# A change to a kernel

A Trainium2 kernel in raw Bass. Each change is traced through the code before it is run; then its result is given, and at the end why.

## The inputs

From the reference program:

~~~python
kernel_name = 'mk_recurrent_d1_jaxref_r2_9a3359'
_drawn_inputs = setup_inputs
def setup_inputs(seed: int=0):
    np.random.seed(seed)
    _w = jnp.asarray
    def _L0_attn_setup():
        import jax, jax.numpy as jnp
        import numpy as np
        D_MODEL = 512
        N_HEADS = 16
        D_K = D_MODEL // N_HEADS
        WINDOW = 256
        NEG_INF = -1e+30
        key = jax.random.key(seed)
        ks = jax.random.split(key, 9)
        d = D_MODEL
        scale = 0.02
        return {'x': jax.random.normal(ks[0], (1, 1024, d), dtype=jnp.float32), 'Wq': jax.random.normal(ks[1], (d, d), dtype=jnp.float32) * scale, 'bq': jax.random.normal(ks[2], (d,), dtype=jnp.float32) * scale, 'Wk': jax.random.normal(ks[3], (d, d), dtype=jnp.float32) * scale, 'bk': jax.random.normal(ks[4], (d,), dtype=jnp.float32) * scale, 'Wv': jax.random.normal(ks[5], (d, d), dtype=jnp.float32) * scale, 'bv': jax.random.normal(ks[6], (d,), dtype=jnp.float32) * scale, 'Wo': jax.random.normal(ks[7], (d, d), dtype=jnp.float32) * scale, 'bo': jax.random.normal(ks[8], (d,), dtype=jnp.float32) * scale}
    _L0_attn_in = _L0_attn_setup()
    def _L0_ffn_setup():
        import jax, jax.numpy as jnp
        import numpy as np
        MAX_VAL = 100.0
        key = jax.random.key(seed)
        k1, k2, k3 = jax.random.split(key, 3)
        B, S, D_IN, D_OUT = (4, 4096, 512, 512)
        x = jax.random.normal(k1, (B, S, D_IN), dtype=jnp.float32)
        weights = jax.random.normal(k2, (D_OUT, D_IN), dtype=jnp.float32)
        scale = jnp.ones((D_OUT,), dtype=jnp.float32)
        bias = jax.random.normal(k3, (D_OUT,), dtype=jnp.float32)
        return {'x': x, 'weights': weights, 'scale': scale, 'bias': bias}
    _L0_ffn_in = _L0_ffn_setup()
    _d = {'L0_attn_x': _L0_attn_in['x'], 'L0_attn_Wq': _L0_attn_in['Wq'], 'L0_attn_bq': _L0_attn_in['bq'], 'L0_attn_Wk': _L0_attn_in['Wk'], 'L0_attn_bk': _L0_attn_in['bk'], 'L0_attn_Wv': _L0_attn_in['Wv'], 'L0_attn_bv': _L0_attn_in['bv'], 'L0_attn_Wo': _L0_attn_in['Wo'], 'L0_attn_bo': _L0_attn_in['bo'], 'L0_ffn_weights': _L0_ffn_in['weights'], 'L0_ffn_scale': _L0_ffn_in['scale'], 'L0_ffn_bias': _L0_ffn_in['bias']}
    _x0 = _d['L0_attn_x']
    _d['L0_attn_x'] = jax.random.normal(jax.random.fold_in(jax.random.key(seed), 1), (8, 1024, 512), dtype=_x0.dtype)
    del _x0
    return _d
def setup_inputs(seed=0):
    import zlib
    import numpy as np
    out = dict(_drawn_inputs(seed))
    spreads = {'L0_ffn_scale': (1.0, 0.2)}
    factors = {'L0_attn_bq': 22.212, 'L0_attn_bk': 64.0, 'L0_ffn_bias': 3.253}
    for name, (base, spread) in spreads.items():
        noise = np.random.default_rng([zlib.crc32(name.encode()), seed]).standard_normal(out[name].shape)
        drawn = base * np.exp(spread * noise) if base else spread * noise
        out[name] = jnp.asarray(drawn.astype(out[name].dtype))
    for name, factor in factors.items():
        out[name] = (out[name] * factor).astype(out[name].dtype)
    return out
~~~

## The kernel

This version passes the check below. Parts that the changes do not touch are left out, as marked.

~~~python
from contextlib import ExitStack
import numpy as np
import concourse.bass as bass
from concourse import mybir
P = 128
B, L, D = 8, 1024, 512
H, DK = 16, 32
NG = 4
NT = 8
NQS = 2
GN = B * NG
NU = GN * NQS
NTILE = B * NT
SW = 32.0
SQ = SW / (DK ** 0.5)
SS = 1.0 / (SW * SW)
# ... lines 17 to 20 left out
NSLOT = 6
# ... lines 22 to 24 left out
AX = mybir.AxisListType
F32 = mybir.dt.float32
F16 = mybir.dt.float16
# ... lines 28 to 83 stand in the diff
        _heads = max(h for h in (1, 2, 4) if h * _w <= 512)
        T_FIRST[_n, _kb] = len(T_TILES)
        T_TILES += [(_n, _kb, _w, range(j, j + _heads)) for j in range(0, 4, _heads)]
        T_LAST[_n, _kb] = len(T_TILES) - 1
CHUNKS.sort(key=lambda c: c[0])
BATCHES.sort(key=lambda c: c[0])
C_AT, B_AT = [c[0] for c in CHUNKS], [c[0] for c in BATCHES]
C_TILES, S_TILES = [c[1] for c in CHUNKS], [c[1] for c in BATCHES]
for _i, _c in enumerate(C_TILES):
    C_LAST[_c[0]] = _i
# ... lines 94 to 107 stand in the diff
ADD_V = [i for i in RING if T_TILES[i][0] in ADDED and by_vector(T_TILES[i][1])]
RING_AT = {i: k for k, i in enumerate(RING)}
ADD_P_AT = {i: k for k, i in enumerate(ADD_P)}
ADD_V_AT = {i: k for k, i in enumerate(ADD_V)}
ADDS_P, ADDS_V = [0] * NU, [0] * NU
for _i in ADD_P:
    ADDS_P[T_TILES[_i][0]] += 1
for _i in ADD_V:
    ADDS_V[T_TILES[_i][0]] += 1
def adds_p(n):
    return sum(ADDS_P[:n + 1])
def adds_v(n):
    return sum(ADDS_V[:n + 1])
def units(n):
    return 12 * (n // 2) + 4 * (n % 2)
SL = len(T_TILES) // GN
def at_c(i):
    return C_AT[i]
# ... lines 126 to 132 stand in the diff
    return at_t(T_LAST[n, kb | 1]) + TM["pv"][n % NQS * 2 + kb // 2] + 0.01 * (kb & 1)
def at_sums(n):
    if n == NU - 1:
        return at_pv(n, 7) + 1.17
# ... lines 137 to 177 left out
def past(kind, a, b=0):
    return at(kind, a, b) + LEN[kind]
# ... lines 180 to 183 left out
BANK, BEFORE = {}, {}
_until, _user = [-999.0] * 4, [None] * 4
for _t, _u in USES:
    _k = min(range(4), key=lambda k: _until[k])
# ... lines 188 to 194 left out
    for _k in _ks:
# ... lines 196 to 209 left out
    x0 = at("x", b, 4 * h)
# ... lines 211 to 213 left out
def in_time(*strands):
    heads = [[next(s, None), s] for s in strands]
    while True:
        now = min((h[0] for h in heads if h[0] is not None), default=None)
        if now is None:
            return
        for h in heads:
            if h[0] == now:
                h[0] = next(h[1], None)
                break
def in_order(*strands):
    heads = [[next(s, None), s] for s in strands]
# ... lines 226 to 233 left out
    def wait_ge(self, sem, value):
        if value > self.met.get(id(sem), 0):
            self.met[id(sem)] = value
            self.eng.wait_ge(sem, value)
def build(nc, x, wqT, wkT, wvT, woT, wfT, bqk_in, bvc_in, bo_in, fsc, fbi, idf, mqk, msk, zrow, out):
    ctx = ExitStack()
    with ctx:
# ... lines 241 to 254 left out
        V = sb("V", [P, NSLOT, NT, P], F32)
        acc = sb("acc", [P, 4, 512], F32)
# ... lines 257 to 268 left out
        ones = sb("ones", [P, DK], F32)
# ... lines 270 to 274 left out
        mv = sb("mv", [P, 4, 2], F32)
        rs = sb("rs", [P, 3, 4], F32)
        ab = sb("ab", [P, 2, 2, 4], F32)
        mx = sb("mx", [P, 2, 2, 16], F32)
        a16 = sb("a16", [P, 2, 32], F16)
# ... lines 280 to 295 left out
        s_pl = [sm(f"s_pl{h}") for h in range(2)]
        s_cd = [sm(f"s_cd{i}") for i in range(2)]
        s_wh, s_wl, s_sg, s_b, s_k = sm("s_wh"), sm("s_wl"), sm("s_sg"), sm("s_b"), sm("s_k")
        s_bp, s_br = sm("s_bp"), sm("s_br")
        s_xt, s_qk, s_vp, s_fp, s_op, s_sm = sm("s_xt"), sm("s_qk"), sm("s_vp"), sm("s_fp"), sm("s_op"), sm("s_sm")
        s_hi, s_lo, s_xd = sm("s_hi"), sm("s_lo"), [sm(f"s_xd{i}") for i in range(2)]
        s_xh, s_xl, s_qh, s_ql, s_v = sm("s_xh"), sm("s_xl"), sm("s_qh"), sm("s_ql"), sm("s_v")
        s_y1, s_t1, s_rt = sm("s_y1"), sm("s_t1"), sm("s_rt")
        s_l0, s_l1, s_lz, s_lx, s_lv, s_lp, s_la, s_ln = sm("s_l0"), [sm(f"s_l1{i}") for i in range(2)], sm("s_lz"), sm("s_lx"), sm("s_lv"), sm("s_lp"), sm("s_la"), sm("s_ln")
        s_S, s_m3, s_m0, s_am, s_a16, s_aT = sm("s_S"), sm("s_m3"), sm("s_m0"), sm("s_am"), sm("s_a16"), sm("s_aT")
        s_C, s_mc, s_ac, s_e, s_rd, s_rq = sm("s_C"), sm("s_mc"), sm("s_ac"), sm("s_e"), [sm(f"s_rd{i}") for i in range(2)], [sm(f"s_rq{i}") for i in range(2)]
        s_T, s_p, s_ap, s_av, s_pv = sm("s_T"), sm("s_p"), sm("s_ap"), sm("s_av"), sm("s_pv")
# ... lines 308 to 321 left out
        def w_load(key, n):
            return s_w[key if key in "vo" else key + "%d" % min(n, 2)]
        def at_split(n):
# ... lines 325 to 331 stand in the diff
                s = (NG * b + g) % NSLOT
                n = min(NG - g, NSLOT - s)
                yield g, s, n
# ... lines 335 to 354 left out
        def gate(i):
# ... lines 356 to 358 left out
            return to[:, (GN - 1) % NSLOT, 512 + 256 * h:768 + 256 * h]
        def outputs_taken(n):
            return (s_or, (n + 1) // 2) if n % 2 else (s_on, n + 1)
# ... lines 362 to 368 stand in the diff
                return pS[:, use[2] % 2, :]
            return pJ[BANK[use]]
# ... lines 371 to 373 left out
        def bank_free(*use):
            if use[:2] == ("o", B - 1) and use[2] >= NT - 2:
                return s_m0, TAKEN[-1]
            old = BEFORE[use]
            if old is None:
                return s_id, 16
# ... lines 380 to 386 stand in the diff
        def s_banks_free(*use):
            for old in S_BEFORE[use]:
                if old is None:
# ... lines 390 to 400 left out
        def _(e):
            ln = Line(e)
            def product(kind, a, b, terms, sem):
                for n, (p, q) in enumerate(terms):
                    if n > 0 and n % 3 == 0:
                        yield at(kind, a, b) + LEN[kind] * n / len(terms)
                    ins = e.matmul(bank(kind, a, b)[:, :], p, q, start=n == 0, stop=n == len(terms) - 1)
                ins.then_inc(sem, 1)
            def transpose_x():
                for b in range(1):
                    for t in range(NT):
# ... lines 412 to 416 left out
                        for c in range(4):
                            ins = e.transpose(x_bank(i)[:, c * P:(c + 1) * P],
# ... lines 419 to 499 left out
            def project_last():
# ... lines 501 to 516 left out
                for t in range(NT // 2, NT):
                    ts = slice(t * P, (t + 1) * P)
                    out = bank("o", b, t)[:, :]
                    ln.wait_ge(s_oh, NU + (t - NT // 2) // 2)
                    e.matmul(out, Onh[:, n, ts], Wh["o"][:, g, :], start=False, stop=False)
                    e.matmul(out, Onh[:, n, ts], Wl["o"][:, g, :], start=False, stop=False)
                    ln.wait_ge(s_ol, NU + (t - NT // 2) // 2)
# ... lines 524 to 530 left out
            def row_sums():
                for n in ADDED:
                    yield at("sm", n)
                    ln.wait_ge(s_av, adds_v(n))
                    ln.wait_ge(s_ap, adds_p(n))
# ... lines 536 to 542 stand in the diff
                for i, (m, qi, width, heads) in enumerate(C_TILES):
                    yield at_c(i)
# ... lines 545 to 550 left out
                    for k, j in enumerate(heads):
                        c0, wide = k * width, width - P
                        if wide > 0:
                            e.matmul(to[:, c0:c0 + wide], q4[0:96, j, qc], k4[0:96, j, 0:wide], start=True, stop=True)
                        ins = e.matmul(to[:, c0 + wide:c0 + width], q4[:, j, qc], k4[:, j, qc], start=True, stop=True)
                    ins.then_inc(s_C, 1)
# ... lines 557 to 576 stand in the diff
                    ins.then_inc(s_S, 1)
            def scores_t():
                for i, (n, kb, width, heads) in enumerate(T_TILES):
                    yield at_t(i)
                    gn, qs = divmod(n, NQS)
# ... lines 582 to 586 left out
                    ln.wait_ge(*placed(gn, qs))
                    ln.wait_ge(*placed(gn, kb // 4))
                    for k, j in enumerate(heads):
                        to, q0 = k * width, 512 - width
                        ins = None
                        if kb >= 4 * qs:
                            ins = e.matmul(slot[:, to:to + P], k4[:, j, kc], q4[:, j, q0:q0 + P],
                                           start=True, stop=True)
                            to, q0 = to + P, q0 + P
                        if q0 < 512:
                            ins = e.matmul(slot[:, to:to + 512 - q0], k4[0:97, j, kc], q4[0:97, j, q0:512],
                                           start=True, stop=True)
                    ins.then_inc(s_T, 1)
            def outputs():
                for n in range(NU):
                    gn, qs = divmod(n, NQS)
                    s, b, nkb = gn % NSLOT, gn // NG, 4 * qs + 4
                    for kb in range(nkb):
                        yield at_pv(n, kb)
                        first, last = T_FIRST[n, kb], T_LAST[n, kb]
                        width, heads = T_TILES[first][2], len(T_TILES[first][3])
# ... lines 608 to 620 left out
        def _(e):
            ln = Line(e)
            def split_weights():
                for n, (key, i) in enumerate(w_pieces):
                    yield at_split(n)
                    ln.wait_ge(w_load(key, i), 16)
                    e.activation(w_part(Wh[key], key, i), w_part(w_stage[key], key, i), ACT.Copy,
                                 scale=SQ if key == "q" else SW).then_inc(s_wh, 1)
            def first_layer_norm():
                for i in range(0, NT, 2):
                    yield at_ln_first(i)[2]
                    ln.wait_ge(s_la, i + 2)
                    e.activation(x_tile(i), x_tile(i), ACT.Identity, scale=ab[:, i // 4, 0, i % 4:i % 4 + 1],
                                 bias=ab[:, i // 4, 1, i % 4:i % 4 + 1]).then_inc(s_ln, 1)
            def split_x():
                for k in range(NTILE - NT):
                    i = NT + k
                    yield at("x", *divmod(i, NT)) + TM["hl"][0]
                    ln.wait_ge(*row_done(i))
                    ln.wait_ge(s_xd[k % 2], 16 * (k // 2))
                    e.activation(HL[k % 2][:, 0, :], x_tile(i), ACT.Copy).then_inc(s_hi, 1)
            def take_xt():
                for b in range(1):
                    for t in range(NT):
                        yield past("x", b, t) + 0.16
                        i = b * NT + t
                        ln.wait_ge(s_xt, i + 1)
                        e.activation(xTh[b % 2][:, :, t * P:(t + 1) * P],
                                     x_bank(i).rearrange("p (c q) -> p c q", c=4),
                                     ACT.Copy).then_inc(s_xh, 1)
            def stage_qk():
                for gn in range(GN):
                    for o in range(4):
                        yield past("qk", gn, o) + TM["stage"][0]
                        which, half = o % 2, o // 2
                        cs = slice(half * 512, half * 512 + 512)
                        ln.wait_ge(s_qk, 4 * gn + o + 1)
# ... lines 658 to 663 stand in the diff
                                     bias=bqk[:, which, gn % NG:gn % NG + 1]).then_inc(s_qh, 1)
            def place_first():
                yield past("qk", 0, 1) + 2.26
                ln.wait_ge(s_qh, 2)
                ln.wait_ge(s_ql, 2)
                for r, parts in enumerate((slice(0, 3, 2), slice(1, 3), slice(0, 4, 3))):
                    for j in range(2, 4):
                        e.dma_start(QK[0][32 * r:32 * r + 32, :, 0, j, :],
                                    sg[32 * j:32 * j + 32, parts, 0:512]).then_inc(s_pl[0], 16)
            def store_v():
                for b in range(B):
                    for t in range(NT):
                        yield past("v", b, t) + TM["vst"][0]
                        ln.wait_ge(s_vp, b * NT + t + 1)
                        for g, s, n in v_parts(b):
# ... lines 679 to 684 stand in the diff
            def probabilities():
                for i, (n, kb, width, heads) in enumerate(T_TILES):
                    yield at_t(i) + TM["pr"][0]
                    cols = width * len(heads)
# ... lines 689 to 695 stand in the diff
                        ln.wait_ge(s_pv, units(n0) + kb0 + 1)
                        if i0 in ADD_P_AT:
                            ln.wait_ge(s_ap, ADD_P_AT[i0] + 1)
                        elif i0 in ADD_V_AT:
                            ln.wait_ge(s_av, ADD_V_AT[i0] + 1)
                    e.activation(probabilities_at(i), bank("t", i)[:, 0:cols], ACT.Exp, scale=SS).then_inc(s_p, 1)
            def sum_rows():
                for i, (n, qi, width, heads) in enumerate(C_TILES):
                    par = n // 2 % 2
                    c = slice(4 * heads[0] + qi, 4 * heads[-1] + qi + 1, 4)
                    yield at_c(i) + TM["ex"][0]
                    ln.wait_ge(s_mc, i + 1)
# ... lines 708 to 730 stand in the diff
                    ln.wait_ge(s_la, 6 + 2 * (i // 4))
                    e.activation(x_tile(i), x_tile(i), ACT.Identity, scale=ab[:, i // 4 % 2, 0, i % 4:i % 4 + 1],
                                 bias=ab[:, i // 4 % 2, 1, i % 4:i % 4 + 1]).then_inc(s_ln, 1)
            def take_outputs():
                for n in range(1, NU - 1, 2):
                    yield at_pv(n, 4 * (n % NQS) + 3) + TM["out"][1]
                    ln.wait_ge(s_pv, units(n + 1))
                    if n < 2:
                        ln.wait_ge(s_xt, NT)
                    ln.wait_ge(s_oh, n - 1)
                    ln.wait_ge(s_ol, n - 1)
                    e.activation(On[n % 2][:, :], pO[:, :], ACT.Copy).then_inc(s_or, 1)
            def high_outputs():
# ... lines 744 to 750 stand in the diff
                    e.activation(Onh[:, s, cs], On[n % 2][:, :], ACT.Copy).then_inc(s_oh, 1)
                for h in range(2):
                    yield END + 0.5 + 0.3 * h
                    ln.wait_ge(s_op, (GN - 1 - NSLOT) // NG * NT + 8)
                    ln.wait_ge(s_on, NU + h)
                    e.activation(last_half(Onh, h), On[1][:, 256 * h:256 * h + 256], ACT.Copy).then_inc(s_oh, 1)
            def gates():
                for i in range(NTILE):
# ... lines 759 to 762 left out
                    else:
                        ln.wait_ge(s_lo, NTILE - NT)
                        ln.wait_ge(s_f, i - NT + 1)
# ... lines 766 to 772 stand in the diff
            ln = Line(e)
            def constants():
                yield -110
                e.memset(ones[:, :], 1.0).then_inc(s_k, 1)
                e.memset(row32[:, :], SW).then_inc(s_k, 1)
                e.memset(a16[:, :, :], 0.0).then_inc(s_k, 1)
# ... lines 779 to 782 left out
            def split_weights():
                for n, (key, i) in enumerate(w_pieces):
                    yield at_split(n) + ((1.32, 0.03)[n] if n < 2 else 0.5)
                    ln.wait_ge(s_wh, n + 1)
                    e.scalar_tensor_tensor(w_part(Wl[key], key, i), w_part(w_stage[key], key, i),
                                           SQ if key == "q" else SW, w_part(Wh[key], key, i), ALU.mult,
                                           ALU.subtract).then_inc(s_wl, 1)
                yield 25
                src = w_stage["f"]
                ln.wait_ge(s_w["f"], 16)
                e.tensor_scalar(src, src, 0.0, 2.0, ALU.is_ge, ALU.mult).then_inc(s_sg, 1)
                ln.wait_ge(s_sg, 1)
                e.tensor_scalar(Wf[:, :, :], src, -1.0, None, ALU.add, saturate=False).then_inc(s_sg, 1)
# ... lines 796 to 851 left out
            def layer_norm():
                v, y, z = (rs[:, k, :] for k in range(3))
                for hb in range(2, 2 * B):
# ... lines 855 to 873 left out
                    e.tensor_scalar(y.bitcast(I32), z.bitcast(I32), -1.0, 1597463007.0, ALU.mult,
                                    ALU.add).then_inc(s_lv, 1)
            def split_x():
                for k in range(NTILE - NT):
                    i = NT + k
                    yield at("x", *divmod(i, NT)) + TM["hl"][1]
                    ln.wait_ge(s_hi, k + 1)
                    e.tensor_tensor(HL[k % 2][:, 1, :], x_tile(i), HL[k % 2][:, 0, :], ALU.subtract).then_inc(s_lo, 1)
            def take_xt():
                for b in range(1):
                    for t in range(NT):
                        yield past("x", b, t) + 0.53
                        i, ts = b * NT + t, slice(t * P, (t + 1) * P)
                        ln.wait_ge(s_xh, i + 1)
                        e.tensor_tensor(xTl[b % 2][:, :, ts], x_bank(i).rearrange("p (c q) -> p c q", c=4),
                                        xTh[b % 2][:, :, ts], ALU.subtract).then_inc(s_xl, 1)
            def stage_qk():
                for gn in range(GN):
                    for o in range(4):
                        yield past("qk", gn, o) + TM["stage"][1]
                        which, half = o % 2, o // 2
                        cs = slice(half * 512, half * 512 + 512)
                        ln.wait_ge(s_qh, 4 * gn + o + 1)
                        e.scalar_tensor_tensor(sg[:, 2 * which + 1, cs], bank("qk", gn, o)[:, :],
                                               bqk[:, which, gn % NG:gn % NG + 1], sg[:, 2 * which, cs], ALU.add,
                                               ALU.subtract).then_inc(s_ql, 1)
            def row_maxima():
# ... lines 901 to 908 stand in the diff
            def maxima():
# ... lines 910 to 922 stand in the diff
                    yield at_last(m) + TM["sh"][m % 2]
                    par = m % 2
                    if par:
# ... lines 926 to 933 stand in the diff
                    e.transpose(aT[:, par, :], a16[:, par, :]).then_inc(s_aT, 1)
            def additions():
# ... lines 936 to 942 stand in the diff
                    ln.wait_ge(s_pv, units(n) + 1)
                    e.tensor_tensor(a, a, PT[:, RING_AT[i] % NPT, 0:width * len(heads)].rearrange(
                        "p (j q) -> p j q", j=len(heads)), ALU.add).then_inc(s_av, 1)
            def normalise():
# ... lines 947 to 962 stand in the diff
                    e.transpose(R[:, :].rearrange("p (a c) -> p a c", c=32), rc[:, :].rearrange(
# ... lines 964 to 970 stand in the diff
                        ln.wait_ge(s_xt, NT)
                    ln.wait_ge(s_oh, n - 1)
# ... lines 973 to 975 left out
            def last_outputs():
                for h in range(2):
                    yield END + 0.3 * h
                    cs = slice(256 * h, 256 * h + 256)
                    ln.wait_ge(s_pv, units(NU))
                    ln.wait_ge(s_R, NU)
                    ln.wait_ge(s_ol, NU - 2)
                    e.tensor_tensor(On[1][:, cs], pO[:, cs], R[:, cs], ALU.mult).then_inc(s_on, 1)
                for h in range(2):
                    yield END + 1.0 + 0.3 * h
                    ln.wait_ge(s_oh, NU + h)
                    e.tensor_tensor(last_half(Onl, h), On[1][:, 256 * h:256 * h + 256], last_half(Onh, h),
                                    ALU.subtract).then_inc(s_ol, 1)
            def gates():
                for i in range(NTILE):
# ... lines 991 to 995 left out
                    e.tensor_tensor(Y[:, :], bank("f", b, t)[:, :], fsb[:, :], ALU.mult).then_inc(s_y1, 1)
# ... lines 997 to 1015 left out
        def _(e):
            ln = Line(e)
            def first_layer_norm():
                for i in range(1, NT, 2):
                    yield at_ln_first(i)[2]
                    ln.wait_ge(s_la, i + 1)
                    e.tensor_scalar(x_tile(i), x_tile(i), ab[:, i // 4, 0, i % 4:i % 4 + 1],
                                    ab[:, i // 4, 1, i % 4:i % 4 + 1], ALU.mult, ALU.add).then_inc(s_lz, 1)
            def layer_norm():
                v, y, z = (rs[:, k, :] for k in range(3))
                for hb in range(2, 2 * B):
                    n = 13 * (hb - 2)
                    par = hb % 2
                    yield at_ln(hb)[1] + 0.7
                    ln.wait_ge(s_lv, hb - 1)
                    for k in range(3):
# ... lines 1032 to 1036 left out
                        e.tensor_scalar(z, z, -0.5, 1.5, ALU.mult, ALU.add).then_inc(s_lp, 1)
# ... lines 1038 to 1043 left out
                    e.tensor_tensor(z, mv[:, :, 0], y, ALU.mult).then_inc(s_lp, 1)
                    e.tensor_scalar(ab[:, par, 0, :], y, 1.0, None, ALU.mult).then_inc(s_la, 1)
                    ln.wait_ge(s_lp, n + 1)
                    e.tensor_scalar(ab[:, par, 1, :], z, -1.0, None, ALU.mult).then_inc(s_la, 1)
            def additions():
# ... lines 1049 to 1055 stand in the diff
                    e.tensor_tensor(a, a, PT[:, RING_AT[i] % NPT, 0:width * len(heads)].rearrange(
                        "p (j q) -> p j q", j=len(heads)), ALU.add).then_inc(s_ap, 1)
            def normalise():
                for n in range(1, NU - 1, 2):
                    yield past("sm", n) + TM["out"][2]
                    ln.wait_ge(s_R, n + 1)
                    ln.wait_ge(*outputs_taken(n))
                    e.tensor_tensor(On[n % 2][:, :], On[n % 2][:, :], R[:, :], ALU.mult).then_inc(s_on, 1)
            def low_outputs():
# ... lines 1065 to 1071 stand in the diff
                for i in range(NTILE):
                    yield at_gate(i, 1)
                    ln.wait_ge(s_y1, i + 1)
                    e.tensor_tensor(Y[:, :], Y[:, :], fbb[:, :], ALU.add).then_inc(s_y2, 1)
                    ln.wait_ge(s_y2, i + 1)
                    e.tensor_scalar(Y[:, :], Y[:, :], MAXV, -MAXV, ALU.min, ALU.max).then_inc(s_y3, 1)
            def results():
                for i in range(NTILE):
# ... lines 1080 to 1087 left out
                    e.tensor_tensor(result(i), gate(i), rest(i), ALU.add).then_inc(s_f, 1)
            in_time(additions(), first_layer_norm(), layer_norm(), normalise(), low_outputs(), gates(), results())
        @block.sync
        def _(e):
# ... lines 1092 to 1134 left out
            def place_qk():
                for gn in range(GN):
                    for half in range(2):
# ... lines 1138 to 1143 left out
                        ln.wait_ge(s_qh, 4 * gn + 2 * half + 2)
                        ln.wait_ge(s_ql, 4 * gn + 2 * half + 2)
                        for r, parts in enumerate((slice(0, 3, 2), slice(1, 3), slice(0, 4, 3))):
# ... lines 1147 to 1153 stand in the diff
                for m in range(NU):
                    yield at_last(m) + TM["sh"][m % 2] + 0.8
                    gn, qs = divmod(m, NQS)
# ... lines 1157 to 1159 left out
                    ln.wait_ge(s_aT, m + 1)
                    row = QK[gn % 2][96:97, 0, qs, :, :].rearrange("p j (q w r) -> p w (j q) r", w=4, r=32)
                    for w in range(4):
                        e.dma_start(row[:, w], aT[32 * w:32 * w + 16, m % 2, :]).then_inc(s_cd[m % 2], 16)
            def move_sums():
                for n in ROW:
# ... lines 1166 to 1176 stand in the diff
            def reload_x():
                for i in range(NTILE - NT):
                    yield max(at("f", *divmod(i, NT)), past("o", *divmod(i - 2, NT)) + 3 if i > 1 else -99)
# ... lines 1180 to 1182 left out
            def last_x():
                yield at_t(T_FIRST[NU - 2, 0]) + 1
                ln.wait_ge(s_T, T_FIRST[NU - 2, 0])
                for i in range(NTILE - NT, NTILE):
                    e.dma_start(rest(i), x_view[i // NT, i % NT]).then_inc(s_rest, 16)
            def results():
                for i in range(NTILE):
                    yield past_o(i) + 2.5
                    if i in LAST_V:
                        ln.wait_ge(s_fv, LAST_V.index(i) + 1)
                    else:
                        ln.wait_ge(s_f, i + 1 - sum(j < i for j in LAST_V))
# ... lines 1195 to 1199 left out
def kernel(L0_attn_x, L0_attn_Wq, L0_attn_bq, L0_attn_Wk, L0_attn_bk, L0_attn_Wv, L0_attn_bv, L0_attn_Wo,
# ... lines 1201 to 1230 left out
    for name, a in named.items():
        arrays[f"in_{name}"] = a
        args.append(nc.dram_tensor(f"in_{name}", a.shape, mybir.dt.from_np(a.dtype), kind="ExternalInput").ap())
    out = nc.dram_tensor("out_0", (B, L, D), F32, kind="ExternalOutput").ap()
    build(nc, *args, out)
    res = run_bass_kernel_spmd(nc, [arrays], core_ids=[0])
    return res.results[0]["out_0"]
~~~

## The check

Each version is built for the chip and then run in the instruction-level simulator with its race detector on. The run must end, and the outputs must be finite and agree with the reference within bounds. A version can fail by a data race, a semaphore race, a deadlock, NaN or inf, wrong values, a read of memory that it has not written, or a refusal by the build. The simulator fills memory that was never written with NaN and refuses most reads of bytes that still belong to an earlier tile.

## Change 1, to the kernel above

~~~diff
--- before.py
+++ after.py
@@ -28,56 +28,60 @@
 F8 = mybir.dt.float8e4
 I32 = mybir.dt.int32
 TM = {
-    "s": ((23.47, 26.38, 14.67, 19.06, 27.78, 32.28, 35.58), (21.14, 23.45, 28.17, 18.39, 32.83, 30.39, 35.65), (20.26, 18.31, 23.42, 26.88, 35.88, 29.2, 34.54), (20.03, 17.99, 22.49, 26.9, 35.91, 33.81, 29.82)),
-    "s0": (21.82, 25.49, 11.96, 19.38, 27.24, 33.51, 35.53),
-    "c0": (0.69, 0.97),
-    "held": (1.13, 0.19, 1.16, 1.96, 2.01, 1.11, 1.53, 0.56),
-    "pv": (1.15, 1.45, 0.32, 1.43, 1.43, 3.49),
-    "x0": (1.88, -2.82, -1.29, -2.04, 9.11, 9.94, 6.0, 7.13),
-    "x": (-109.57, -108.5, -98.07, -86.65, -71.06, -69.03, -62.93, -50.69),
-    "qk0": (-82.23, -78.99, -64.41, -72.29),
-    "qk": ((-18.19, -15.63, -2.04, 2.7), (-20.54, -16.08, -4.6, -1.86), (-15.89, -14.91, -5.64, 4.62), (-16.61, -13.97, -2.28, 5.09)),
-    "v0": (-36.1, -29.88, -46.81, -20.63, 1.43, 3.42, 3.45, 10.86),
-    "v": (-77.03, -66.73, -58.78, -44.99, -39.48, -36.1, -29.69, -7.77),
-    "f9": (-87.14, -78.95, -76.18, -66.01, -55.87, -40.24, -34.03, -28.22),
-    "f": (-16.65, -9.39, -2.19, 11.21, 26.12, 36.5, 45.03, 46.85),
-    "o9": (-20.91, -12.08, -5.06, 0.01, -0.49, 0.43, 1.24, -16.95),
-    "o": (-3.66, 1.32, 16.28, 20.02, 31.54, 45.71, 47.93, 63.64),
-    "sm": (3.81, -1.21),
-    "gate": (-1.2, -0.68, 6.05, 3.78, 5.69),
-    "ln": ((-50.48, -31.74, -23.24, 38.64), (-77.34, 7.21, 6.71, 22.77), (-13.29, -0.06, -4.5, 6.8)),
-    "mx": (0.55, 0.01, -0.22),
-    "sh": (3.33, 1.77),
-    "c": ((0.78, 0.97), (-0.06, 1.16), (0.81, 0.94), (-1.1, 1.16)),
-    "ex": (0.45, 1.14),
-    "mv": (2.03,),
-    "stage": (-0.94, -0.03),
-    "hl": (-6.3, 0.01),
-    "pr": (-0.09,),
-    "add": (2.82, 4.38),
-    "nrm": (-0.49, 0.77, 0.09, -0.83),
-    "out": (1.73, 3.88, 2.46),
-    "hi": ((3.8, 6.15), (2.95, 8.3)),
-    "vst": (0.51,),
-    "res": (0.42, 1.37),
+    "s": ((18.0, 21.0, 24.0, 27.0, 30.0, 33.0, 36.0), (18.0, 21.0, 24.0, 27.0, 30.0, 33.0, 36.0), (18.0, 21.0, 24.0, 27.0, 30.0, 33.0, 36.0), (18.0, 21.0, 24.0, 27.0, 30.0, 33.0, 36.0)),
+    "s0": (18.0, 21.0, 24.0, 27.0, 30.0, 33.0, 36.0),
+    "e": ((-10.0, -8.0, -6.0), (8.0, 11.0, 14.0)),
+    "held": (0.82, 1.57, 1.44, 1.41, 0.5, 1.22, 1.5, 1.17),
+    "pv": (1.48, 1.49, 0.06, 1.45, 1.78, 2.47),
+    "x0": (0.68, 1.31, 1.3, -2.76, 9.02, 5.57, 6.61, 8.83),
+    "x": (-99.48, -93.46, -92.95, -79.46, -65.25, -65.54, -54.46, -51.24),
+    "qk0": (-82.07, -81.51, -72.68, -71.43),
+    "qk": ((-18.0, -14.0, -2.0, 4.0), (-18.0, -14.0, -2.0, 4.0), (-18.0, -14.0, -2.0, 4.0), (-18.0, -14.0, -2.0, 4.0)),
+    "v0": (-54.74, -33.75, -37.62, -22.04, -8.65, 0.53, 4.84, 6.54),
+    "v": (-78.34, -72.69, -60.39, -46.55, -44.49, -39.58, -27.73, -16.87),
+    "f9": (-86.99, -82.71, -74.11, -64.75, -49.8, -48.43, -31.75, -26.2),
+    "f": (-18.65, -16.2, -1.76, 4.83, 18.97, 25.92, 38.53, 47.38),
+    "o9": (-16.27, -14.4, -4.73, -8.0, 1.35, 1.58, -3.53, 4.81),
+    "o": (-6.33, 0.77, 17.02, 20.16, 34.8, 41.08, 43.3, 60.64),
+    "sm": (1.88, 0.01),
+    "gate": (-1.93, -0.63, 2.68, 4.45, 5.68),
+    "ln": ((-51.1, 1.09, -14.66, 13.29), (-86.18, 6.43, -4.97, 9.34), (-13.68, 1.61, -4.49, 6.14)),
+    "mx": (0.59, 0.71, 0.2),
+    "sh": (1.5, 2.61),
+    "c": ((0.0, 1.6), (0.0, 1.6), (0.0, 1.6), (0.0, 1.6)),
+    "ex": (1.0, 1.2),
+    "mv": (3.0,),
+    "stage": (-0.42, 0.3),
+    "hl": (-2.23, -1.5),
+    "pr": (0.06,),
+    "add": (2.82, 3.16),
+    "nrm": (0.41, 1.17, 0.2, 0.4),
+    "out": (0.7, 1.45, 1.13),
+    "hi": ((2.2, 4.28), (3.0, 2.95)),
+    "vst": (-0.3,),
+    "res": (0.41, 1.52),
 }
+EARLY = (0, 2)
+ADDED = [n for n in range(NU) if n % NQS or n in EARLY]
+ROW = [n for n in range(NU) if n not in ADDED]
+ADD_AT = {n: k for k, n in enumerate(ADDED)}
 CHUNKS, C_LAST = [], {}
 BATCHES, B_LAST = [], {}
 T_TILES, T_FIRST, T_LAST = [], {}, {}
 for _n in range(NU):
     _k = 0
-    if _n % NQS == 0:
+    if _n not in ADD_AT:
         for _qi in range(4):
             _w = (_qi + 1) * P
             _heads = max(h for h in (1, 2, 4) if h * _w <= 512)
             for _j in range(0, 4, _heads):
-                _c = TM["c"][_n // 2 % NG] if _n else TM["c0"]
+                _c = TM["c"][_n // 2 % NG]
                 CHUNKS.append((38 * (_n // 2 - 1) + _c[0] + _c[1] * _k, (_n, _qi, _w, range(_j, _j + _heads))))
                 _k += 1
     else:
-        for _part in range(2):
-            for _blocks in (((0, 128, 0), (1, 256, 128)), ((2, 384, 0),), ((3, 512, 0),)) if _part else tuple(((q, 512, 0),) for q in range(4)):
-                BATCHES.append((38 * (_n // 2 - 1) + (TM["s"][_n // 2 % NG] if _n > 1 else TM["s0"])[_k], (_n, _part, _blocks)))
+        for _part in range(_n % NQS + 1):
+            for _blocks in (((0, 128, 0), (1, 256, 128)), ((2, 384, 0),), ((3, 512, 0),)) if _part == _n % NQS else tuple(((q, 512, 0),) for q in range(4)):
+                BATCHES.append((38 * (_n // 2 - 1) + (TM["e"][_n // 2] if _n % NQS == 0 else TM["s"][_n // 2 % NG] if _n > 1 else TM["s0"])[_k], (_n, _part, _blocks)))
                 _k += 1
     for _kb in range(4 * (_n % NQS) + 4):
         _w = 512 - max(0, P * (_kb - 4 * (_n % NQS)))
@@ -94,14 +98,12 @@
 for _i, _c in enumerate(S_TILES):
     B_LAST[_c[0], _c[1]] = _i
 T_FIRST[NU, 0] = len(T_TILES)
-ROW = [n for n in range(NU) if n % NQS == 0]
-ADDED = [n for n in range(NU) if n % NQS]
 RING = [i for i, (n, kb, w, hs) in enumerate(T_TILES) if kb > 0 or n not in ADDED]
 TAKEN = [0]
 for _c in S_TILES:
     TAKEN.append(TAKEN[-1] + len(_c[2]))
 def last_batch(n):
-    return max(B_LAST[n, 0], B_LAST[n, 1])
+    return max(B_LAST[n, part] for part in range(n % NQS + 1))
 def by_vector(kb):
     return kb >= 6
 ADD_P = [i for i in RING if T_TILES[i][0] in ADDED and not by_vector(T_TILES[i][1])]
@@ -126,7 +128,7 @@
 def at_s(i):
     return B_AT[i]
 def at_last(n):
-    return at_s(last_batch(n)) if n % NQS else at_c(C_LAST[n])
+    return at_s(last_batch(n)) if n in ADD_AT else at_c(C_LAST[n])
 def at_t(i):
     return i + 0.3
 def at_pv(n, kb):
@@ -325,7 +327,11 @@
             key, i = w_pieces[n]
             return (FIRST + (-0.6, 2.32)[n] if n < 2 else -75.57 + 0.4 * n if n < 6 else -66.89 + 0.3 * n if n < 8 else -40 + n if n < 12 else 10 + 0.5 * n)
         def placed(gn, half):
-            return s_pl[half], (12 if half else 13) * 16 * (gn + 1)
+            return s_pl[half], 12 * 16 * (gn + 1) + (0 if half else 16 * sum(2 * g in ROW for g in range(gn + 1)))
+        def sums_of(n):
+            return acc[:, :, :] if n not in EARLY else V[:, 4:6, :, :].rearrange("p s t q -> p (s t q)").rearrange("p (j c) -> p j c", j=4)
+        def row_count(n):
+            return sum(m % 4 == n % 4 for m in ROW[:ROW.index(n) + 1])
         def v_parts(b):
             g = 0
             while g < NG:
@@ -362,7 +368,7 @@
         def probabilities_at(i):
             n, kb, width, heads = T_TILES[i]
             if kb == 0 and n in ADDED:
-                return acc[:, heads[0], :]
+                return sums_of(n)[:, heads[0], :]
             return PT[:, RING_AT[i] % NPT, 0:width * len(heads)]
         def bank(*use):
             if use[:2] == ("o", B - 1) and use[2] >= NT - 2:
@@ -380,7 +386,7 @@
             if old[0] == "t":
                 return s_p, old[1] + 1
             if old[0] == "sm":
-                return s_rt, old[1] // 2 + 1
+                return s_rt, ADD_AT[old[1]] + 1
             if old[0] == "s":
                 return s_m3, TAKEN[old[1] + 1]
             return taken(*old)
@@ -536,7 +542,7 @@
                     ln.wait_ge(*bank_free("sm", n))
                     ln.wait_ge(s_k, 3)
                     for j in range(4):
-                        ins = e.matmul(bank("sm", n)[32 * j:32 * j + 32, :], ones[:, :], acc[:, j, :],
+                        ins = e.matmul(bank("sm", n)[32 * j:32 * j + 32, :], ones[:, :], sums_of(n)[:, j, :],
                                        start=True, stop=True)
                     ins.then_inc(s_sm, 1)
             def row_scores():
@@ -557,20 +563,20 @@
             def scores():
                 for i, (m, part, blocks) in enumerate(S_TILES):
                     yield at_s(i)
-                    gn = m // 2
+                    gn, qs = divmod(m, NQS)
                     ln.wait_ge(*bank_free("s", i))
                     for signal in s_banks_free("s", i):
                         ln.wait_ge(*signal)
-                    ln.wait_ge(s_qh, 4 * gn + 3 + part)
+                    ln.wait_ge(s_qh, 4 * gn + 2 + qs + part)
                     ln.wait_ge(s_msk, 16)
                     to = [pS[:, 0, :], pS[:, 1, :], pS[:, 2, :], bank("s", i)[:, :]]
                     for qi, w, c0 in blocks:
-                        q0, k0 = 512 + P * qi, 512 * part
+                        q0, k0 = 512 * qs + P * qi, 512 * part
                         for j in range(4):
                             r = slice(32 * j, 32 * j + 32)
                             ins = e.matmul(to[j][:, c0:c0 + w], sg[r, 0, q0:q0 + P], sg[r, 2, k0:k0 + w],
-                                           start=True, stop=not part)
-                        if part:
+                                           start=True, stop=part < qs)
+                        if part == qs:
                             for j in range(4):
                                 r = slice(32 * j, 32 * j + 32)
                                 ins = e.matmul(to[j][:, c0 + w - P:c0 + w], mk[r, 0, :], mk[r, 1, :], start=False, stop=True)
@@ -658,6 +664,8 @@
                         ln.wait_ge(s_b, 2)
                         if gn > 0:
                             ln.wait_ge(*placed(gn - 1, half))
+                            if o == 0 and 2 * gn - 2 in EARLY:
+                                ln.wait_ge(s_S, last_batch(2 * gn - 2) + 1)
                             if o > 0:
                                 ln.wait_ge(s_S, (B_LAST[2 * gn - 1, 0], last_batch(2 * gn - 1), B_LAST[2 * gn - 1, 1])[o - 1] + 1)
                         e.activation(sg[:, 2 * which, cs], bank("qk", gn, o)[:, :], ACT.Identity,
@@ -679,6 +687,8 @@
                             old = NG * b + g + n - 1 - NSLOT
                             if old >= 0:
                                 ln.wait_ge(s_pv, 12 * old + 12)
+                            if b == 1:
+                                ln.wait_ge(s_sm, ADD_AT[EARLY[-1]] + 1)
                             ins = e.activation(V[:, s:s + n, t, :], bank("v", b, t)[:, g * P:(g + n) * P].rearrange(
                                 "p (n q) -> p n q", n=n), ACT.Copy)
                         ins.then_inc(s_v, 1)
@@ -689,7 +699,8 @@
                     ln.wait_ge(s_T, i + 1)
                     ln.wait_ge(s_wl, w_split["k", NG - 1])
                     if i not in RING_AT:
-                        ln.wait_ge(s_sm, n // 2)
+                        if n > 1:
+                            ln.wait_ge(s_sm, ADD_AT[n - 2] + 1)
                     elif RING_AT[i] >= NPT:
                         i0 = RING[RING_AT[i] - NPT]
                         n0, kb0, _, _ = T_TILES[i0]
@@ -708,23 +719,31 @@
                     ln.wait_ge(s_k, 3)
                     if n > 1:
                         ln.wait_ge(s_aT, n - 1)
+                    if n - 2 in C_LAST:
                         ln.wait_ge(s_e, C_LAST[n - 2] + 1)
                     e.activation(a16[:, 0, c], mx[:, 0, 0, c], ACT.Copy, scale=-SS).then_inc(s_ac, 1)
                     yield at_c(i) + TM["ex"][1]
                     ln.wait_ge(s_ac, i + 1)
-                    if n > 3:
-                        ln.wait_ge(s_rd[par], 16 * (n // 4))
+                    if row_count(n) > 1:
+                        ln.wait_ge(s_rd[par], 16 * (row_count(n) - 1))
                     for k, j in enumerate(heads):
                         part = pS[:, S_BANK["c", i], k * width:(k + 1) * width]
                         ins = e.activation(part, part, ACT.Exp, bias=a16[:, 0, 4 * j + qi:4 * j + qi + 1], scale=SS,
                                            accum_out=rS[:, par, 4 * j + qi:4 * j + qi + 1])
                     ins.then_inc(s_e, 1)
-            def odd_shifts():
-                for m in ADDED:
+            def shifts():
+                for k, m in enumerate(ADDED):
                     yield at_last(m) + TM["sh"][1] + 0.2
-                    ln.wait_ge(s_am, m // 2 + 1)
-                    ln.wait_ge(s_aT, m - 1)
-                    e.activation(a16[:, 1, 0:16], mx[:, 0, 1, :], ACT.Copy, scale=-SS).then_inc(s_a16, 1)
+                    if m % NQS:
+                        ln.wait_ge(s_am, m // 2 + 1)
+                        ln.wait_ge(s_aT, m - 1)
+                        e.activation(a16[:, 1, 0:16], mx[:, 0, 1, :], ACT.Copy, scale=-SS).then_inc(s_a16, 1)
+                    else:
+                        ln.wait_ge(s_m0, TAKEN[last_batch(m) + 1])
+                        ln.wait_ge(s_m3, TAKEN[last_batch(m) + 1])
+                        ln.wait_ge(s_k, 3)
+                        ln.wait_ge(s_aT, m - 1)
+                        e.activation(a16[:, 0, 0:16], mx[:, 0, 0, :], ACT.Copy, scale=-SS).then_inc(s_a16, 1)
             def normalise_x():
                 for i in range(NT, NTILE):
                     yield at_ln(i // 4)[3] + 1.0 * (i % 4)
@@ -744,7 +763,7 @@
                 for n in range(NU - 1):
                     gn, qs = divmod(n, NQS)
                     s, cs = gn % NSLOT, slice(qs * 512, qs * 512 + 512)
-                    yield (past("sm", n) if n % NQS else at_pv(n, 3)) + TM["hi"][0][n % 2]
+                    yield past("sm", n) + TM["hi"][0][1] if n in ADD_AT else at_pv(n, 3) + TM["hi"][0][0]
                     ln.wait_ge(s_on, n + 1)
                     if gn >= NSLOT:
                         ln.wait_ge(s_op, (gn - NSLOT) // NG * NT + 4 * qs + 4)
@@ -766,7 +785,7 @@
                         if i - NTILE + NT in (4, 5):
                             ln.wait_ge(s_o[i % 2], 16 * (NTILE - NT) // 2)
                     e.activation(gate(i), Y[:, :], ACT.Tanh, scale=0.5).then_inc(s_th, 1)
-            in_time(probabilities(), sum_rows(), odd_shifts(), normalise_x(), take_outputs(), split_weights(), first_layer_norm(), split_x(), take_xt(), stage_qk(), place_first(), store_v(),
+            in_time(probabilities(), sum_rows(), shifts(), normalise_x(), take_outputs(), split_weights(), first_layer_norm(), split_x(), take_xt(), stage_qk(), place_first(), store_v(),
                     high_outputs(), gates())
         @block.vector
         def _(e):
@@ -901,8 +920,10 @@
                 for i, (m, qi, width, heads) in enumerate(C_TILES):
                     yield at_c(i) + TM["mx"][2]
                     ln.wait_ge(s_C, i + 1)
-                    if m > 1:
+                    if m - 2 in C_LAST:
                         ln.wait_ge(s_ac, C_LAST[m - 2] + 1)
+                    else:
+                        ln.wait_ge(s_a16, ADD_AT[m - 2] + 1)
                     e.tensor_reduce(mx[:, 0, 0, 4 * heads[0] + qi:4 * heads[-1] + qi + 1:4],
                                     pS[:, S_BANK["c", i], 0:width * len(heads)].rearrange("p (j k) -> p j k", j=len(heads)),
                                     AX.X, ALU.max).then_inc(s_mc, 1)
@@ -910,13 +931,15 @@
                 for i, (m, part, blocks) in enumerate(S_TILES):
                     yield at_s(i) + TM["mx"][0]
                     ln.wait_ge(s_S, i + 1)
-                    ln.wait_ge(s_a16, m // 2)
+                    par = m % 2
+                    if m > 1:
+                        ln.wait_ge(s_a16, ADD_AT[m - 2] + 1)
                     for qi, w, c0 in blocks:
-                        e.tensor_reduce(mx[:, 1, part, 12 + qi:13 + qi], bank("s", i)[:, c0:c0 + w], AX.X,
+                        e.tensor_reduce(mx[:, par, part, 12 + qi:13 + qi], bank("s", i)[:, c0:c0 + w], AX.X,
                                         ALU.max).then_inc(s_m3, 1)
                     yield at_s(i) + TM["mx"][1]
                     for qi, w, c0 in blocks:
-                        e.tensor_reduce(mx[:, 1, part, :].rearrange("p (j q) -> p j q", q=4)[:, 0:3, qi],
+                        e.tensor_reduce(mx[:, par, part, :].rearrange("p (j q) -> p j q", q=4)[:, 0:3, qi],
                                         pS[:, :, c0:c0 + w], AX.X, ALU.max).then_inc(s_m0, 1)
             def shifts():
                 for m in range(NU):
@@ -926,8 +949,9 @@
                         ln.wait_ge(s_m0, TAKEN[last_batch(m) + 1])
                         ln.wait_ge(s_m3, TAKEN[last_batch(m) + 1])
                         e.tensor_reduce(mx[:, 0, 1, :], mx[:, 1, :, :].rearrange("p r c -> p c r"), AX.X, ALU.max).then_inc(s_am, 1)
-                        yield at_last(m) + TM["sh"][1] + 0.5
-                        ln.wait_ge(s_a16, m // 2 + 1)
+                    yield at_last(m) + TM["sh"][m % 2] + (0.5 if m in ADD_AT else 0)
+                    if m in ADD_AT:
+                        ln.wait_ge(s_a16, ADD_AT[m] + 1)
                     else:
                         ln.wait_ge(s_ac, C_LAST[m] + 1)
                     ln.wait_ge(s_cd[par], 64 * (m // 2))
@@ -936,7 +960,7 @@
                 for k, i in enumerate(ADD_V):
                     n, kb, width, heads = T_TILES[i]
                     yield at_t(i) + TM["add"][1]
-                    a = acc[:, heads[0]:heads[-1] + 1, 512 - width:512]
+                    a = sums_of(n)[:, heads[0]:heads[-1] + 1, 512 - width:512]
                     ln.wait_ge(s_p, i + 1)
                     ln.wait_ge(s_ap, adds_p(n))
                     ln.wait_ge(s_av, k)
@@ -947,16 +971,16 @@
                 for n in range(NU):
                     if n in ROW:
                         yield at_pv(n, 3) + TM["nrm"][2]
-                        ln.wait_ge(s_rq[n // 2 % 2], 64 * (n // 4 + 1))
+                        ln.wait_ge(s_rq[n // 2 % 2], 64 * row_count(n))
                         ln.wait_ge(s_on, n)
                         e.reciprocal(rc[:, :], rq[:, n // 2 % 2].rearrange("p i q -> p q i")).then_inc(s_rc, 1)
                         yield at_pv(n, 3) + TM["nrm"][3]
                     else:
                         yield past("sm", n) + TM["nrm"][0]
-                        ln.wait_ge(s_sm, n // 2 + 1)
+                        ln.wait_ge(s_sm, ADD_AT[n] + 1)
                         ln.wait_ge(s_on, n)
                         e.transpose(R[:, :], bank("sm", n)[:, :]).then_inc(s_rt, 1)
-                        ln.wait_ge(s_rt, n // 2 + 1)
+                        ln.wait_ge(s_rt, ADD_AT[n] + 1)
                         e.reciprocal(rc[:, :], R[:, :].rearrange("p (a c) -> p a c", c=32)[:, :, 0]).then_inc(s_rc, 1)
                         yield past("sm", n) + TM["nrm"][1]
                     ln.wait_ge(s_rc, n + 1)
@@ -964,7 +988,7 @@
                         "p (a c) -> p a c", c=1).broadcast_to([P, 16, 32])).then_inc(s_R, 1)
             def outputs():
                 for n in range(0, NU, 2):
-                    yield at_pv(n, 3) + TM["out"][0]
+                    yield at_pv(n, 3) + TM["out"][0] if n not in EARLY else past("sm", n) + TM["nrm"][1] + 1.4
                     ln.wait_ge(s_pv, units(n + 1))
                     ln.wait_ge(s_R, n + 1)
                     if n == 0:
@@ -1049,7 +1073,7 @@
                 for k, i in enumerate(ADD_P):
                     n, kb, width, heads = T_TILES[i]
                     yield at_t(i) + TM["add"][0]
-                    a = acc[:, heads[0]:heads[-1] + 1, 512 - width:512]
+                    a = sums_of(n)[:, heads[0]:heads[-1] + 1, 512 - width:512]
                     ln.wait_ge(s_p, i + 1)
                     ln.wait_ge(s_ap, k - 3)
                     ln.wait_ge(s_pv, units(n) + 1)
@@ -1065,7 +1089,7 @@
                 for n in range(NU - 1):
                     gn, qs = divmod(n, NQS)
                     s, cs = gn % NSLOT, slice(qs * 512, qs * 512 + 512)
-                    yield (past("sm", n) if n % NQS else at_pv(n, 3)) + TM["hi"][1][n % 2]
+                    yield past("sm", n) + TM["hi"][1][1] if n in ADD_AT else at_pv(n, 3) + TM["hi"][1][0]
                     ln.wait_ge(s_oh, n + 1)
                     e.tensor_tensor(Onl[:, s, cs], On[n % 2][:, :], Onh[:, s, cs], ALU.subtract).then_inc(s_ol, 1)
             def gates():
@@ -1147,7 +1171,7 @@
                             for j in range(4 if gn > 0 or half > 0 else 2):
                                 e.dma_start(dst[32 * r:32 * r + 32, :, half, j, :],
                                             sg[32 * j:32 * j + 32, parts, cs]).then_inc(s_pl[half], 16)
-                        if half == 0:
+                        if half == 0 and 2 * gn in ROW:
                             ln.wait_ge(s_mask[gn % 2], 16)
                             e.dma_start(dst[96:97, 0, half, :, :], zrow).then_inc(s_pl[half], 16)
             def shift_rows():
@@ -1166,11 +1190,11 @@
                     par = n // 2 % 2
                     yield at_last(n) + TM["mv"][0]
                     ln.wait_ge(s_e, C_LAST[n] + 1)
-                    if n > 3:
+                    if row_count(n) > 1:
                         ln.wait_ge(s_rc, n - 3)
                     e.dma_start(moved[par], rS[:, par, :]).then_inc(s_rd[par], 16)
                     yield at_last(n) + TM["mv"][0] + 3.93
-                    ln.wait_ge(s_rd[par], 16 * (n // 4 + 1))
+                    ln.wait_ge(s_rd[par], 16 * row_count(n))
                     for j in range(4):
                         e.dma_start(rq[32 * j:32 * j + 32, par, :, :],
                                     moved[par].rearrange("(i b) (j q) -> j b i q", b=32, j=4)[j]).then_inc(s_rq[par], 16)
~~~

### Trace

1. Hunks in order.
- Constants: new `TM` times; `EARLY = (0, 2)`; `ADDED`, `ROW`, `ADD_AT`; units 0 and 2 move from `CHUNKS` to `BATCHES`.
- `last_batch`, `at_last`: part range, membership test.
- `placed`, `sums_of`, `row_count`: counts on `s_pl`; `V[:, 4:6]` as a second accumulator.
- `probabilities_at`, `bank_free("sm")`, `row_sums`: `sums_of`, `s_rt`.
- `scores`: query half, mask and `s_qh` by `qs`.
- `stage_qk`: extra `s_S` wait at `o == 0`.
- `store_v`: `s_sm` wait for `b == 1`.
- `probabilities`, `sum_rows`, ACT `shifts`: `s_sm`, `s_e`, `s_rd`, `s_a16`, `a16`.
- Vector: `row_maxima`, `maxima`, `shifts`, `additions`, `normalise`, `outputs`; `mx`, `s_a16`, `s_sm`, `s_rt`.
- Pool: `additions` through `sums_of`; times of `low_outputs`.
- Sync: the `zrow` DMA only for `ROW`; `move_sums` counts.

2. Lists. NU = 64. `ADDED` = 0, 1, 2, 3, 5, 7, ..., 63, so `ADD_AT` is 0, 1, 2, 3 for the first four, 4 for 5, 33 for 63. `ROW` = 4, 6, ..., 62. `ADD_AT[n] + 1` counts finished members of `ADDED`, and `s_sm`, `s_rt`, `s_a16` are each incremented once per member in that order. These counts agree.

3. Early accumulator. `V[:, 4:6, :, :]` is 2 x 8 x 128 = 2048 F32 per partition, viewed as 4 x 512, the shape of `acc`. Does V data land there too soon? Batch 0 fills slots 0 to 3. Batch 1 starts at slot 4 with n = 2, and waits `ln.wait_ge(s_sm, ADD_AT[EARLY[-1]] + 1)` = 3, so the sum matmuls of units 0, 1, 2 are done. Units 0 and 2 share the region: unit 2's kb = 0 tiles wait `s_sm >= ADD_AT[0] + 1` = 1. PV reads slots 4 and 5 first for gn = 4 and 5. Closed.

4. Score batches. For m = 0: `qs` = 0, part 0 only, `q0 = P*qi`, `k0 = 0`, `s_qh >= 2`, which covers o = 0 and 1. `part == qs` adds the diagonal mask, and `stop=part < qs` leaves the group open until it. For gn = 1, o = 0 rewrites `sg[:, 0, 0:512]` and waits `s_S >= last_batch(0) + 1`; o = 1 waits on a batch of unit 1, which is later in the sorted list (-38 + 18 against -38 - 6). Closed.

5. Maxima and shifts. Unit 0 writes `mx[:, 0, 0, :]`: column 12 + qi from the bank and three heads from `pS`, for four qi, so all 16 values. ACT waits `s_m0` and `s_m3` for the last early batch, then writes `a16[:, 0, 0:16]` after `s_k >= 3`. Unit 2's maxima wait `s_a16 >= 1`; unit 2's shift waits `s_aT >= 1`. For `row_maxima` at m = 4, m - 2 is not in `C_LAST`, so it waits `s_a16 >= ADD_AT[2] + 1` = 3. Odd units use `mx[:, 1]` and `mx[:, 0, 1]`. Closed.

6. Row-path counts. `row_count(4)` = `row_count(6)` = 1, `row_count(8)` = 2. `move_sums` waits `s_rd >= 16`, and `normalise` waits `s_rq >= 64` for n = 4, which matches one transfer of 16 and four of 16. The overwrite at n = 8 waits `s_rd >= 16` and `s_rc >= 5`. Closed.

7. `placed(0, 0)`: 192 + 0. `place_first` gives 6 DMAs and sync 6, 12 x 16 = 192, with no `zrow`. `placed(2, 0)` = 576 + 16, unit 4 being in `ROW`. Counts agree. The block now skipped for gn 0 and 1 also held `ln.wait_ge(s_mask[gn % 2], 16)`; whether `shift_rows` waits for that load itself is in omitted lines, so this stays open.

8. Pool additions. The lines are `ln.wait_ge(s_ap, k - 3)`, then `e.tensor_tensor(a, a, PT[...], ALU.add).then_inc(s_ap, 1)`. Each one reads and rewrites `a`. The wait promises that operations up to k - 4 have completed. Does that cover every earlier write to the same head?

9. Odd units first. `by_vector` sends kb >= 6 to the Vector engine, so Pool has kb 1 to 5. Widths are 512, 512, 512, 512, 384, all with one head per tile, four tiles per block. Operation k touches the same head as k - 4, and `k - 3` is exactly sufficient.

10. Unit 0. Tiles: kb = 0 is i = 0..3; kb = 1, width 384, one head, i = 4..7; kb = 2, width 256, two heads, i = 8, 9; kb = 3, width 128, four heads, i = 10. All of kb 1 to 3 is below 6, so Pool gets seven operations:
- k = 0..3: heads 0, 1, 2, 3, columns 128:512.
- k = 4: heads 0 and 1, columns 256:512. It needs operations 0 and 1; the wait is `s_ap >= 1`, operation 0 only.
- k = 5: heads 2 and 3. It needs operations 2 and 3; the wait is `s_ap >= 2`, operations 0 and 1 only.
- k = 6: heads 0 to 3, columns 384:512. It needs operations 4 and 5; the wait is `s_ap >= 3`.
The overlap is a read after write and a write after write on the V region.

11. Does another wait order these? `s_p >= i + 1` leads back to ACT's probabilities. Those wait on `s_ap` only for reuse of a ring slot, when `RING_AT[i] >= NPT`; for k = 6 the ring index is 6, and covering operation 5 would need NPT = 1. NPT's line is omitted, but a ring of one slot could not support the four-operation distance in `k - 3`. `s_pv >= units(0) + 1` = 1 concerns kb = 0 only. `row_sums` waits for all additions, but that is downstream. No other Pool strand falls between these additions in unit 0. Not closed.

12. Does Pool's program order suffice? The Trainium skill says of GPSIMD that consecutive Pool instructions are not a barrier between the cores, though each core serves its own 16 partitions, and these adds keep partitions fixed. So silicon may well be right. The detector's demand is seen in the code: Pool waits on its own `s_lp` before reading `z`, on its own `s_y2` before clipping `Y`, and `k - 3` itself would be needless if order alone were accepted. The Vector version, whose tiles also have two and four heads, waits `s_av >= k`, all earlier ones. The Pool wait has not followed the new tile shapes.

13. Unit 2 repeats the pattern: its Pool operations come after unit 1's 20, at k = 27..33. k = 31 waits `s_ap >= 28`, missing operation 28 on head 1.

14. Remaining places. `normalise` for n = 0 waits `s_sm >= 1` and its own `s_rt >= 1`. The Vector transpose at `at_last + 2.0` waits for ACT's shift at `at_last + 2.81`, whose maxima at +0.71 already stand earlier on the Vector queue, so no cycle shows. Two to four rearranges of one contiguous slice are legal operands.

15. Weighing: counts, accumulator sharing with V and the shift path close. The unclosed fault is the Pool self-dependence in units 0 and 2, present on every schedule and met in the first unit. The mask-load ordering of step 7 is only possible. The forecast is a data race on `V[:, 4:6]` between Pool additions; values would probably be right otherwise.

Verdict before the run: it fails with a data race (chance of passing: 12 in 100).

### Result

The version failed with a data race.

~~~text
RaceCondition: Single-core race (core 0)
READ(V) without proper synchronization with prior op WRITE(V) which is Pool instruction #26, but this READ is only synchronized with Pool instructions through #25.
Prior Instruction I-23337 :  PL TensorTensor wait:S[s_p]>=6 out=[dt.float32@V_set+4736:[[6144, 128], [1, 384]]] in=[dt.float32@V_set+4736:[[6144, 128], [1, 384]], dt.float32@PT_set+512:[[6144, 128], [1, 384]]] op=AluOpType.add  update:S[s_ap]++1
Current Instruction I-23344 :  PL TensorTensor wait:S[s_ap]>=1 out=[dt.float32@V_set+4352:[[6144, 128], [512, 2], [1, 256]]] in=[dt.float32@V_set+4352:[[6144, 128], [512, 2], [1, 256]], dt.float32@PT_set+2048:[[6144, 128], [1, 512]]] op=AluOpType.add  update:S[s_ap]++1
~~~

## Trying a fix

Step 10 found it. `V_set+4736` is head 1 from column 128, operation k = 1; `V_set+4352` is heads 0 and 1 from column 256, operation k = 4, whose `s_ap>=1` omits k = 1. Step 13's unit 2 repeats it. Early units need all k earlier additions.

~~~diff
--- before.py
+++ after.py
@@ -1076,5 +1076,5 @@
                     a = sums_of(n)[:, heads[0]:heads[-1] + 1, 512 - width:512]
                     ln.wait_ge(s_p, i + 1)
-                    ln.wait_ge(s_ap, k - 3)
+                    ln.wait_ge(s_ap, k if n in EARLY else k - 3)
                     ln.wait_ge(s_pv, units(n) + 1)
                     e.tensor_tensor(a, a, PT[:, RING_AT[i] % NPT, 0:width * len(heads)].rearrange(
~~~

In units 0 and 2 each Pool addition now waits for all k before it, which covers heads 0 to 3 at every width. Odd units keep one head per tile, four tiles per block, where `k - 3` suffices. The count comes from earlier instructions of the same queue, so no cycle arises. The remaining risk is a second fault, above all the mask load's ordering for gn 0 and 1, no longer carried by `placed`. Chance of passing: 69 in 100.

The patched version passed the check.

The run confirms that the cause was right and that nothing else fails the check; the patched version was not run on a chip. The patch adds more order than needed. "Early units need all k earlier additions" is false: only those sharing a head matter. k = 4 needs `s_ap` at 2, and k = 1 to 3 need no earlier addition of their unit. The patch supplies the order that the check asks for; on a chip the values were likely right without it, as told below. No other place needs mending.

## Why change 1 failed

The detector does not take Pool's program order as ordering a read after a write, as the message shows. The fixed distance in `k - 3` protected the passing kernel because Pool then saw only single-head tiles, four per block.

On a chip likely only the checker objects: all 128 partitions start alike, so each Q7 core rereads its own partitions, and the Trainium skill describes a core starting the next instruction after finishing its share.

The trace in hindsight. The deciding steps are 8 to 11.

Step 14's "Two to four rearranges" is false: `sums_of` has two.

Step 11 rested on a guess about the left-out NPT and tested it for k = 6 only; for k = 4 the ring would have had to be at most 3 slots. The printed `PT_set` stride of 6144, over 512 per slot, makes it 12, so no ring wait applied in unit 0, whose ring indices end at 6.

Step 7's open doubt about `s_mask` stands unchanged in the patched version, which the check accepted. Step 13's pair in unit 2 was not reached by the failing run; the patched version gives k = 31 a wait of 31 instead of 28.

To carry over. When a change sends new tile shapes through a loop whose self-wait is a fixed distance such as `k - 3`, recompute for each shape which earlier instructions last wrote the same bytes.
